# A change to a kernel

A Trainium2 kernel in raw Bass. Each change is traced through the code before it is run; then its result is given, and at the end why.

## The inputs

From the reference program:

~~~python
kernel_name = 'mk_macaron_d1_jaxref_r8_a850a0'
_drawn_inputs = setup_inputs
def setup_inputs(seed: int=0):
    np.random.seed(seed)
    _w = jnp.asarray
    def _L0_attn_setup():
        import jax, jax.numpy as jnp
        import numpy as np
        D_MODEL = 128
        NUM_HEADS = 16
        HEAD_DIM = D_MODEL // NUM_HEADS
        ALPHA = 1.0
        key = jax.random.key(seed)
        ks = jax.random.split(key, 9)
        B, T, D = (2, 256, D_MODEL)
        s = 1.0 / np.sqrt(D)
        inp = {'x': jax.random.normal(ks[0], (B, T, D), dtype=jnp.float32), 'Wq': jax.random.uniform(ks[1], (D, D), jnp.float32, -s, s), 'bq': jax.random.uniform(ks[2], (D,), jnp.float32, -s, s), 'Wk': jax.random.uniform(ks[3], (D, D), jnp.float32, -s, s), 'bk': jax.random.uniform(ks[4], (D,), jnp.float32, -s, s), 'Wv': jax.random.uniform(ks[5], (D, D), jnp.float32, -s, s), 'bv': jax.random.uniform(ks[6], (D,), jnp.float32, -s, s), 'Wo': jax.random.uniform(ks[7], (D, D), jnp.float32, -s, s), 'bo': jax.random.uniform(ks[8], (D,), jnp.float32, -s, s)}
        return inp
    _L0_attn_in = _L0_attn_setup()
    def _L0_ffn_setup():
        import jax, jax.numpy as jnp
        import numpy as np
        B, T, D, E, K = (2, 256, 128, 8, 2)
        H = 2 * D
        key = jax.random.key(seed)
        ks = jax.random.split(key, 5)
        s = 0.02
        return {'x': jax.random.normal(ks[0], (B, T, D), jnp.float32), 'Wr': jax.random.normal(ks[1], (D, E), jnp.float32) * s, 'br': jnp.zeros((E,), jnp.float32), 'W1': jax.random.normal(ks[2], (E, D, H), jnp.float32) * s, 'b1': jnp.zeros((E, H), jnp.float32), 'W2': jax.random.normal(ks[3], (E, H, D), jnp.float32) * s, 'b2': jnp.zeros((E, D), jnp.float32)}
    _L0_ffn_in = _L0_ffn_setup()
    _d = {'L0_attn_x': _L0_attn_in['x'], 'L0_attn_Wq': _L0_attn_in['Wq'], 'L0_attn_bq': _L0_attn_in['bq'], 'L0_attn_Wk': _L0_attn_in['Wk'], 'L0_attn_bk': _L0_attn_in['bk'], 'L0_attn_Wv': _L0_attn_in['Wv'], 'L0_attn_bv': _L0_attn_in['bv'], 'L0_attn_Wo': _L0_attn_in['Wo'], 'L0_attn_bo': _L0_attn_in['bo'], 'L0_ffn_Wr': _L0_ffn_in['Wr'], 'L0_ffn_br': _L0_ffn_in['br'], 'L0_ffn_W1': _L0_ffn_in['W1'], 'L0_ffn_b1': _L0_ffn_in['b1'], 'L0_ffn_W2': _L0_ffn_in['W2'], 'L0_ffn_b2': _L0_ffn_in['b2']}
    _x0 = _d['L0_attn_x']
    _d['L0_attn_x'] = jax.random.normal(jax.random.fold_in(jax.random.key(seed), 1), (32, 256, 128), dtype=_x0.dtype)
    del _x0
    return _d
def setup_inputs(seed=0):
    import zlib
    import numpy as np
    out = dict(_drawn_inputs(seed))
    spreads = {'L0_ffn_br': (0.0, 0.1), 'L0_ffn_b1': (0.0, 0.555), 'L0_ffn_b2': (0.0, 0.1)}
    factors = {'L0_attn_bq': 8.0, 'L0_attn_bk': 8.0}
    for name, (base, spread) in spreads.items():
        noise = np.random.default_rng([zlib.crc32(name.encode()), seed]).standard_normal(out[name].shape)
        drawn = base * np.exp(spread * noise) if base else spread * noise
        out[name] = jnp.asarray(drawn.astype(out[name].dtype))
    for name, factor in factors.items():
        out[name] = (out[name] * factor).astype(out[name].dtype)
    return out
~~~

## The kernel

This version passes the check below. Parts that the changes do not touch are left out, as marked.

~~~python
import concourse.bass as bass
from concourse import mybir
from contextlib import ExitStack
F32 = mybir.dt.float32
F32R = mybir.dt.float32r
BF16 = mybir.dt.bfloat16
ALU = mybir.AluOpType
ACT = mybir.ActivationFunctionType
AX = mybir.AxisListType
P = 128
D = 128
T = 256
B = 32
CH = 512
TT = CH // P
NC = B * T // CH
H, HD = 16, 8
E, HID = 8, 256
EPS = 1e-5
QSCALE = 1.0 / float(HD) ** 0.5
# ... lines 21 to 27 stand in the diff
    return k if k < 2 else 2 * k - 2
def call_ff2(k):
    return 2 * k + 3 if k < NC - 2 else 16 + k
# ... lines 31 to 38 stand in the diff
    for k in range(32):
        if k < HSLOT and there(c + 1):
# ... lines 41 to 62 stand in the diff
                out.append(("seed_x2", c - 1))
            if 3 <= k <= 6:
                out.append(("normalise", c - 1, k - 3))
            if k == 7:
                out.append(("transpose_o", c - 1))
            if k == 8:
                out.append(("project_o", c - 1))
                out.append(("ln_stats", 2, c - 1))
            if k == 9:
                out.append(("ln_apply", 2, c - 1))
            if k == 10:
# ... lines 74 to 82 stand in the diff
        if there(c) and k == 17:
            out.append(("send_max", c))
        if there(c + 1):
# ... lines 86 to 97 left out
        if there(c + 2):
            if k == 24:
                out.append(("ln_stats", 1, c + 2))
            if k == 25:
                out.append(("ln_apply", 1, c + 2))
            if k == 26:
# ... lines 104 to 119 stand in the diff
        def sb(name, shape, dt=F32):
            return ctx.enter_context(nc.sbuf_tensor(name, shape, dt))
        def sem(name):
            return ctx.enter_context(nc.semaphore(name))
        w1_f = sb("w1_f", [P, E * HID])
        w1_hi = sb("w1_hi", [P, E * HID], F32R)
        w1_lo = sb("w1_lo", [P, E * HID], F32R)
# ... lines 127 to 134 stand in the diff
        wv_sb = sb("wv_sb", [P, D])
        wo_sb = sb("wo_sb", [P, D])
        bq_sb = sb("bq_sb", [P, 1])
        bqs_sb = sb("bqs_sb", [P, 1])
        bk_sb = sb("bk_sb", [P, 1])
        bv_bc = sb("bv_bc", [P, D])
# ... lines 141 to 147 stand in the diff
        x1 = sb("x1", [P, 2, TT, D])
        x2 = sb("x2", [P, 2, TT, D])
        y_out = sb("y_out", [P, 2, TT, D])
        stats = sb("stats", [P, 2, TT, 6])
        mv = sb("mv", [P, 2, TT, 2])
# ... lines 153 to 159 stand in the diff
        xf_lo = sb("xf_lo", [P, 2, CH], F32R)
        logit = sb("logit", [P, TT, E])
        top = sb("top", [P, TT])
# ... lines 163 to 182 left out
        mx = sb("mx", [P, TT, H])
# ... lines 184 to 187 left out
        prob = sb("prob", [P, 8, 2, 3, P])
# ... lines 189 to 194 left out
        score_ps = ctx.enter_context(nc.psum_tensor("score_ps", [P, 2, CH], F32))
        o_ps = ctx.enter_context(nc.psum_tensor("o_ps", [P, CH], F32))
        shared_ps = ctx.enter_context(nc.psum_tensor("shared_ps", [P, CH], F32))
# ... lines 198 to 203 stand in the diff
        up_filled = sem("up_filled")
        up_relued = sem("up_relued")
        down_filled = sem("down_filled")
        down_added = sem("down_added")
        stats_done = [sem(f"stats_done{i}") for i in range(2)]
        moments_done = [sem(f"moments_done{i}") for i in range(2)]
# ... lines 210 to 216 stand in the diff
        gates_done = sem("gates_done")
        gate_exp = sem("gate_exp")
        qsplit = sem("qsplit")
        ksplit = sem("ksplit")
        qk_out = sem("qk_out")
        qk_in = sem("qk_in")
        max_filled = sem("max_filled")
        max_taken = sem("max_taken")
        max_step = sem("max_step")
# ... lines 226 to 231 stand in the diff
        held = sem("held")
        x2_seeded = sem("x2_seeded")
        LOADS = 26
        GATE_STEPS, SPLIT_STEPS, MAX_STEPS = 10, 4, 5
        block = ctx.enter_context(nc.Block())
# ... lines 237 to 239 left out
            def count(self, f):
                if self.i is None:
                    return f(0)
                return f(0) + self.i * (f(2) - f(0))
        def phases(eng, body):
# ... lines 245 to 247 left out
                for c in range(LOOP_FROM, LOOP_FROM + 2):
                    body(Phase(c, i))
            for c in range(LOOP_TO, NC + 2):
# ... lines 251 to 257 stand in the diff
            return ph.count(f)
        def call(which, k):
            return call_ff1(k) if which == 1 else call_ff2(k)
        def hold(eng):
            eng.sem_inc(held, 1)
        def ln_count(ph, which, k, per):
            return ph.count(lambda o: per * (k + o if which == 0 else call(which, k + o)))
# ... lines 265 to 275 stand in the diff
                sp.dma_start(st[0][ROWS_QK:64, :, :], rows).then_inc(loaded, 16)
            for st, rows in ((q_st, qrows), (k_st, krows)):
                for i, a in ((0, 1), (1, 0), (1, 1)):
                    sp.dma_start(st[i][64 * a + ROWS_QK:64 * a + 64, :, :], rows).then_inc(loaded, 16)
            for k in range(2):
                sp.dma_start(x_in[:, k, :, :], x_v[k]).then_inc(x_loaded[k], 16)
            def body(ph):
                for s in steps(ph.c):
# ... lines 284 to 305 left out
                    if s[0] == "project_v":
# ... lines 307 to 309 left out
                        for z, part, dup in ((zq, q_part, False), (zk, k_part, True)):
# ... lines 311 to 315 left out
                            else:
                                src = (part[:, 0:3, :], part[:, 0:2, :], part[:, 0:1, :])
                            for (r0, r1), sr in zip(((0, 3), (3, 5), (5, 6)), src):
                                sp.dma_start(z[c % 2, :, r0:r1, :], sr).then_inc(qk_out, 16)
# ... lines 320 to 326 stand in the diff
                            for a in range(2):
                                sp.dma_start(st[c % 2][64 * a:64 * a + ROWS_QK, :, :], zr[a]).then_inc(qk_in, 16)
            phases(sp, body)
            for k in range(2):
                sp.wait_ge(out_stored[k], 16 * NC // 2)
        @block.gpsimd
        def _(pool):
# ... lines 334 to 337 left out
            for st in v_st:
                last = nc.gpsimd.memset(st[:, :, :, HD:HD + 1], 1.0)
            last.then_inc(cleared, 1)
            pool.wait_ge(loaded, 16 * LOADS)
            def body(ph):
                for s in steps(ph.c):
# ... lines 344 to 361 left out
                    if s[0] == "project_k":
# ... lines 363 to 373 left out
                        pool.wait_ge(ksplit, step(2))
                        hold(pool)
                        nc.gpsimd.tensor_copy(k_part[:, 1, :], k_rest[:, :]).then_inc(ksplit, 1)
# ... lines 377 to 387 stand in the diff
                        which, k, t = s[1:]
                        tile = ph.count(lambda o: HSLOT * call(which, k + o) + t)
                        act.wait_ge(up_filled, tile + 1)
                        if HSLOT * call(which, k) + t >= 4:
                            act.wait_ge(down_filled, tile - t % 2 - 2)
# ... lines 393 to 421 stand in the diff
                    if s[0] == "transpose_g":
                        act.wait_ge(shared_filled, shared_count(ph, s))
                        nc.scalar.activation(gates_t[:, :], shared_ps[0:E, :], ACT.Copy).then_inc(shared_emptied, 1)
                    if s[0] == "project_q":
                        c = s[1]
                        act.wait_ge(shared_filled, shared_count(ph, s))
                        if c >= 1:
                            act.wait_ge(qsplit, ph.count(lambda o: SPLIT_STEPS * (c + o)))
                        nc.scalar.activation(q_f[:, :], shared_ps[:, :], ACT.Identity, bias=bqs_sb[:, 0:1],
                                             scale=QSCALE).then_inc(shared_emptied, 1)
# ... lines 432 to 438 left out
                    if s[0] == "send_max":
# ... lines 440 to 443 left out
                        nc.scalar.activation(mx_t[:, :], shared_bf[0:3 * H, 0:CH], ACT.Copy)\
                            .then_inc(shared_emptied, 1)
                    if s[0] == "transpose_o":
                        act.wait_ge(shared_filled, shared_count(ph, s))
                        nc.scalar.activation(o_nt[:, :], shared_ps[:, :], ACT.Copy).then_inc(shared_emptied, 1)
            phases(act, body)
        @block.vector
# ... lines 451 to 467 stand in the diff
                        at = ph.count(lambda o: HSLOT * call(which, k + o) + t)
                        dve.wait_ge(down_filled, at + 1)
                        if e >= 1:
                            dve.wait_ge(down_added, at - 1)
                        elif half == 0:
                            dve.wait_ge(shared_emptied, shared_count(ph, ("bias_down", which, k)))
                        for tt in (2 * half, 2 * half + 1):
                            last = nc.vector.scalar_tensor_tensor(
# ... lines 476 to 479 left out
                    if s[0] == "ln_stats":
# ... lines 481 to 492 left out
                        first = k == 0 and which < 2
# ... lines 494 to 496 left out
                        for tt in range(TT):
                            nc.vector.bn_aggr(mv[:, m, tt, :], stats[:, m, tt, :]).then_inc(moments_done[m], 1)
                    if s[0] == "ln_apply":
                        which, k = s[1], s[2]
                        m = min(which, 1)
                        src = (x1, x_in, x2)[which]
                        dve.wait_ge(rstd_done[m], ln_count(ph, which, k, 1) + 1)
                        dve.wait_ge(moments_done[m], ln_count(ph, which, k, TT) + TT)
# ... lines 505 to 533 stand in the diff
                            dve.wait_ge(gate_step, ph.count(lambda o: GATE_STEPS * call(which, k + o) + j))
# ... lines 535 to 543 stand in the diff
                            .then_inc(gate_step, 1)
                        step(1)
                        nc.vector.tensor_tensor(below[:, :, :], logit[:, :, :],
# ... lines 547 to 603 left out
                    if s[0] == "project_v":
# ... lines 605 to 610 left out
                        for tt in range(TT):
                            last = nc.vector.tensor_tensor(
                                v_st[c % 2][:, tt, :, 0:HD],
                                shared_ps[:, tt * D:(tt + 1) * D].rearrange("p (h d) -> p h d", d=HD),
# ... lines 615 to 632 stand in the diff
                                                mx[:, :, :].rearrange("p t (h a) -> p t a h", a=2), -1.0, None,
                                                ALU.mult).then_inc(max_step, 1)
                        step(1)
                        if c >= 1:
                            dve.wait_ge(shared_filled, shared_count(ph, ("send_max", c - 1)))
# ... lines 638 to 645 left out
                    if s[0] == "normalise":
                        c, tt = s[1], s[2]
# ... lines 648 to 656 left out
                    if s[0] == "project_o":
                        c = s[1]
                        dve.wait_ge(shared_filled, shared_count(ph, s))
                        dve.wait_ge(x2_seeded, ph.count(lambda o: c + o + 1))
                        nc.vector.tensor_tensor(x2[:, c % 2, :, :], shared_ps[:, :].rearrange("p (t d) -> p t d", d=D),
                                                x2[:, c % 2, :, :], ALU.add).then_inc(shared_emptied, 1)
            phases(dve, body)
# ... lines 664 to 670 stand in the diff
                mm(out, hi, x_lo, start=False, stop=False)
                return mm(out, lo, x_hi, start=False, stop=True)
            def body(ph):
                for s in steps(ph.c):
                    if s[0] in SHARED and SHARED_AT[s] > 0:
                        pe.wait_ge(shared_emptied, shared_count(ph, s) - 1)
                    if s[0] == "up":
                        which, k, t = s[1:]
# ... lines 679 to 703 stand in the diff
                        pe.wait_ge(xn_done[m], ln_count(ph, which, k, TT) + TT)
                        for tt in range(TT):
# ... lines 706 to 715 stand in the diff
                        n = call(which, k)
                        pe.wait_ge(gates_done, ph.count(lambda o: call(which, k + o) + 1))
                        hold(pe)
                        for tt in range(TT):
                            last = tr(shared_ps[0:E, tt * P:(tt + 1) * P], gates[:, n % 2, tt, :], id_f[:, :])
                        last.then_inc(shared_filled, 1)
                    if s[0] == "bias_down":
                        for tt in range(TT):
                            last = mm(shared_ps[:, tt * D:(tt + 1) * D], gates_t[:, tt * P:(tt + 1) * P], b2_sb[:, :],
                                      start=True, stop=True)
# ... lines 726 to 756 stand in the diff
                        pe.wait_ge(max_step, ph.count(lambda o: MAX_STEPS * (c + o + 1)))
                        hold(pe)
                        for tt in range(TT):
# ... lines 760 to 783 stand in the diff
                            for j in range(2):
                                for hh in range(4):
                                    h = 4 * g + hh
                                    p = prob[:, h % 8, b, 0:2, :] if j == 0 else prob[:, h % 8, b, 2:3, :]
                                    last = mm(o_ps[32 * hh:32 * hh + 32, b * T + j * P:(b + 1) * T],
                                              v_st[c % 2][:, 2 * b + j, h, :], p, start=j == 0, stop=j == 1)
                        last.then_inc(pv_filled, 1)
                    if s[0] == "normalise":
                        c, tt = s[1], s[2]
                        if tt == 0:
                            pe.wait_ge(o_copied, ph.count(lambda o: 4 * (c + o) + 4))
                        for g in range(4):
                            last = tr(shared_ps[:, g * P:(g + 1) * P], o_t[:, g, tt * P:(tt + 1) * P], id_f[:, :])
                        last.then_inc(shared_filled, 1)
                    if s[0] == "transpose_o":
                        for tt in range(TT):
                            last = tr(shared_ps[:, tt * P:(tt + 1) * P], o_n[:, tt, :], id_f[:, :])
                        last.then_inc(shared_filled, 1)
                    if s[0] == "project_o":
                        for tt in range(TT):
                            last = mm(shared_ps[:, tt * D:(tt + 1) * D], o_nt[:, tt * P:(tt + 1) * P], wo_sb[:, :],
# ... lines 805 to 807 left out
def kernel(L0_attn_x, L0_attn_Wq, L0_attn_bq, L0_attn_Wk, L0_attn_bk, L0_attn_Wv, L0_attn_bv, L0_attn_Wo,
# ... lines 809 to 813 left out
    lay = np.ascontiguousarray
    a = {
        "x": lay(np.asarray(L0_attn_x).reshape(B * T, D)),
        "wq": lay(np.asarray(L0_attn_Wq).T), "bq": lay(np.asarray(L0_attn_bq).reshape(D, 1)),
# ... lines 818 to 824 stand in the diff
        "b2": lay(np.asarray(L0_ffn_b2)),
    }
# ... lines 827 to 839 stand in the diff
    for name, arr in a.items():
        arrays[name + "_dram"] = arr
        args.append(nc.dram_tensor(name + "_dram", arr.shape, mybir.dt.from_np(arr.dtype), kind="ExternalInput").ap())
    for name in ("zq", "zk"):
        args.append(nc.dram_tensor(name, [2, P, PIECES, CH], BF16, kind="Internal").ap())
    args.append(nc.dram_tensor("out_dram", [B * T, D], F32, kind="ExternalOutput").ap())
# ... lines 846 to 848 left out
~~~

## The check

Each version is built for the chip and then run in the instruction-level simulator with its race detector on. The run must end, and the outputs must be finite and agree with the reference within bounds. A version can fail by a data race, a semaphore race, a deadlock, NaN or inf, wrong values, a read of memory that it has not written, or a refusal by the build. The simulator fills memory that was never written with NaN and refuses most reads of bytes that still belong to an earlier tile.

## Change 1, to the kernel above

~~~diff
--- before.py
+++ after.py
@@ -21,7 +21,9 @@
 PIECES = 6
 ROWS_QK = PIECES * HD
 ROWS_A = ROWS_QK + 2
-ROWS_B = ROWS_A + 3
+ROWS_M = ROWS_A + 3
+MASKED = ((0, 128), (0, 64), (64, 64))
+ROWS_B = ROWS_M + 2 * len(MASKED)
 HSLOT = 16
 LOOP_FROM, LOOP_TO = 2, 14
 def call_ff1(k):
@@ -31,8 +33,8 @@
 def steps(c):
     def there(k):
         return 0 <= k < NC
-    att_b = {19: [0], 20: [1], 21: [2], 22: [3, 4], 23: [5], 24: [6], 25: [7, 8], 26: [9], 27: [10],
-             28: [11, 12], 29: [13], 30: [14], 31: [15]}
+    places = [(k, place) for k in range(19, 32) for place in range(3)]
+    exp_at = [places[u * len(places) // (2 * H)] for u in range(2 * H)]
     out = []
     if there(c + 2) and c + 2 >= 2:
         out.append(("load_x", c + 2))
@@ -41,22 +43,30 @@
             out.append(("up", 1, c + 1, k))
         if k >= HSLOT and there(c - 1):
             out.append(("up", 2, c - 1, k - HSLOT))
-        if there(c) and k < H:
-            out.append(("score_max", c, k))
-        if there(c) and k in att_b:
-            out.append(("score_exp", c, att_b[k][0]))
+        def score(place):
+            if there(c) and k < H and place != 1:
+                out.append(("score_max", c, k, place // 2))
+            if there(c) and (k, place) in exp_at:
+                u = exp_at.index((k, place))
+                out.append(("score_exp", c, u // 2, u % 2))
+                if u % 8 == 2 and u > 8:
+                    out.append(("pv", c, u // 8 - 1))
+        down = None
         if k < 2 and there(c - 2):
-            out.append(("down", 2, c - 2, 14 + k))
+            down = ("down", 2, c - 2, 14 + k)
         if 2 <= k < 18 and there(c + 1):
-            out.append(("down", 1, c + 1, k - 2))
+            down = ("down", 1, c + 1, k - 2)
         if k >= 18 and there(c - 1):
-            out.append(("down", 2, c - 1, k - 18))
+            down = ("down", 2, c - 1, k - 18)
+        score(0)
+        if down:
+            out.append(down + (0,))
+        score(1)
+        if down:
+            out.append(down + (1,))
+        score(2)
         if k == 2 and there(c - 2):
             out.append(("store", c - 2))
-        if there(c) and k in att_b and len(att_b[k]) > 1:
-            out.append(("score_exp", c, att_b[k][1]))
-        if there(c) and k in (24, 27, 30):
-            out.append(("pv", c, (k - 24) // 3))
         if there(c - 1):
             if k == 1:
                 out.append(("pv", c - 1, 3))
@@ -74,9 +84,11 @@
                 out.append(("transpose_x", 2, c - 1))
             if k == 11:
                 out.append(("route", 2, c - 1))
-            if k == 13:
+            if k == 12:
+                out.append(("gate", 2, c - 1))
+            if k == 14:
                 out.append(("transpose_g", 2, c - 1))
-            if k == 14:
+            if k == 15:
                 out.append(("bias_down", 2, c - 1))
         if there(c) and k == 16:
             out.append(("split_max", c))
@@ -104,16 +116,18 @@
                 out.append(("transpose_x", 1, c + 2))
             if k == 27:
                 out.append(("route", 1, c + 2))
-            if k == 29:
+            if k == 28:
+                out.append(("gate", 1, c + 2))
+            if k == 30:
                 out.append(("transpose_g", 1, c + 2))
-            if k == 30:
+            if k == 31:
                 out.append(("bias_down", 1, c + 2))
     return out
-SHARED = ("normalise", "transpose_o", "project_o", "transpose_x", "route", "transpose_g", "bias_down",
-          "send_max", "project_q", "project_k", "project_v")
+SHARED = ("normalise", "transpose_o", "project_o", "transpose_x", "route", "gate", "transpose_g",
+          "bias_down", "send_max", "project_q", "project_k", "project_v")
 SHARED_AT = {s: n for n, s in enumerate(s for c in range(-2, NC + 2) for s in steps(c) if s[0] in SHARED)}
 def macaron_kernel(nc, x, wq, bq, wk, bk, wv, bv, wo, bo, wr, br, w1, b1, w2, b2,
-                   ident, ident_b, mask_b, tri, qrows, krows, zq, zk, out):
+                   ident, ident_b, mask, tri, qrows, krows, zq, zk, out):
     x_v = x.rearrange("(c t p) d -> c p t d", t=TT, p=P)
     out_v = out.rearrange("(c t p) d -> c p t d", t=TT, p=P)
     with ExitStack() as ctx:
@@ -127,8 +141,11 @@
         w2_sb = sb("w2_sb", [P, E, 2, D])
         b1_sb = sb("b1_sb", [P, E * 2])
         b2_sb = sb("b2_sb", [E, D])
-        wr_sb = sb("wr_sb", [P, E])
-        br_bc = sb("br_bc", [P, E])
+        wr_f = sb("wr_f", [P, E])
+        wr_hi = sb("wr_hi", [P, P], F32R)
+        wr_lo = sb("wr_lo", [P, P], F32R)
+        br_sb = sb("br_sb", [E, 1])
+        logit_t = sb("logit_t", [E, CH])
         wqk_f = sb("wqk_f", [P, 2, D])
         wqk_hi = sb("wqk_hi", [P, 2, D], F32R)
         wqk_lo = sb("wqk_lo", [P, 2, D], F32R)
@@ -141,7 +158,8 @@
         bo_bc = sb("bo_bc", [P, D])
         id_f = sb("id_f", [P, P])
         id_b = sb("id_b", [P, P], BF16)
-        mask_sb = sb("mask_sb", [P, P], BF16)
+        mask_sb = sb("mask_sb", [P, 2 * P])
+        score_junk = sb("score_junk", [P, 2, 3 * P], BF16)
         tri_sb = sb("tri_sb", [P, E, E])
         minus_half = sb("minus_half", [P, TT])
         x_in = sb("x_in", [P, 2, TT, D])
@@ -153,7 +171,7 @@
         var_eps = sb("var_eps", [P, 2, TT])
         rstd = sb("rstd", [P, 2, TT])
         xn = sb("xn", [P, 2, TT, D])
-        xt = sb("xt", [P, 2, CH])
+        xt = sb("xt", [P, CH])
         xa_hi = sb("xa_hi", [P, CH], F32R)
         xa_lo = sb("xa_lo", [P, CH], F32R)
         xf_hi = sb("xf_hi", [P, 2, CH], F32R)
@@ -198,6 +216,7 @@
         shared_bf = shared_ps[:, :].bitcast(BF16)
         loaded = sem("loaded")
         weights_split = sem("weights_split")
+        rows_cleared = sem("rows_cleared")
         cleared = sem("cleared")
         x_loaded = [sem(f"x_loaded{i}") for i in range(2)]
         out_stored = [sem(f"out_stored{i}") for i in range(2)]
@@ -210,7 +229,8 @@
         var_done = [sem(f"var_done{i}") for i in range(2)]
         rstd_done = [sem(f"rstd_done{i}") for i in range(2)]
         xn_done = [sem(f"xn_done{i}") for i in range(2)]
-        xsplit = [sem(f"xsplit{i}") for i in range(2)]
+        xsplit = sem("xsplit")
+        xf_hi_done = sem("xf_hi_done")
         shared_filled = sem("shared_filled")
         shared_emptied = sem("shared_emptied")
         gate_step = sem("gate_step")
@@ -226,6 +246,7 @@
         max_in = sem("max_in")
         exp_filled = sem("exp_filled")
         exp_done = sem("exp_done")
+        causal_done = sem("causal_done")
         pv_filled = sem("pv_filled")
         o_copied = sem("o_copied")
         rec_done = sem("rec_done")
@@ -251,7 +272,7 @@
                 body(Phase(c))
         def shared_count(ph, s):
             def f(o):
-                at = s[:-1] + (s[-1] + o,) if s[0] in ("transpose_x", "route", "transpose_g", "bias_down", "transpose_o",
+                at = s[:-1] + (s[-1] + o,) if s[0] in ("transpose_x", "route", "gate", "transpose_g", "bias_down", "transpose_o",
                                                        "project_o", "send_max", "project_q", "project_k",
                                                        "project_v") else (s[0], s[1] + o, s[2])
                 return SHARED_AT[at] + 1
@@ -265,11 +286,11 @@
         @block.sync
         def _(sp):
             for dst, src in ((w1_f[:, :], w1), (w2_sb[:, :, :, :], w2), (b1_sb[:, :], b1), (b2_sb[:, :], b2),
-                             (wr_sb[:, :], wr), (br_bc[:, :], br.partition_broadcast(P)),
+                             (wr_f[:, :], wr), (br_sb[:, :], br),
                              (wqk_f[:, 0, :], wq), (wqk_f[:, 1, :], wk), (wv_sb[:, :], wv), (wo_sb[:, :], wo),
                              (bq_sb[:, :], bq), (bk_sb[:, :], bk), (bv_bc[:, :], bv.partition_broadcast(P)),
                              (bo_bc[:, :], bo.partition_broadcast(P)), (id_f[:, :], ident), (id_b[:, :], ident_b),
-                             (mask_sb[:, :], mask_b), (tri_sb[:, :, :].rearrange("p e f -> p (e f)"),
+                             (mask_sb[:, :], mask), (tri_sb[:, :, :].rearrange("p e f -> p (e f)"),
                                                        tri.partition_broadcast(P))):
                 sp.dma_start(dst, src).then_inc(loaded, 16)
             for st, rows in ((q_st, qrows), (k_st, krows)):
@@ -320,7 +341,7 @@
                         sp.wait_ge(qk_out, ph.count(lambda o: 96 * (c + o + 1)))
                         hold(sp)
                         if c >= 2:
-                            sp.wait_ge(exp_filled, ph.count(lambda o: H * (c + o - 1)))
+                            sp.wait_ge(exp_filled, ph.count(lambda o: 2 * H * (c + o - 1)))
                             hold(sp)
                         for z, st in ((zq, q_st), (zk, k_st)):
                             zr = z[c % 2].rearrange("(t a d) r n -> a (d r) t n", a=2, d=HD)
@@ -377,11 +398,19 @@
                         pool.wait_ge(ksplit, step(3))
                         nc.gpsimd.tensor_tensor(k_part[:, 2, :], k_rest[:, :], k_part[:, 1, :], ALU.subtract)\
                             .then_inc(ksplit, 1)
+                    if s[0] == "score_exp":
+                        c, h, b = s[1:]
+                        pool.wait_ge(exp_done, ph.count(lambda o: 2 * H * (c + o) + 2 * h + b + 1))
+                        hold(pool)
+                        diag = prob[:, h % 8, b, 0:3:2, :]
+                        nc.gpsimd.affine_select(out=diag, in_=diag, compare_op=ALU.is_ge, fill=0.0, base=0,
+                                                pattern=[[0, 2], [1, P]], channel_multiplier=-1)\
+                            .then_inc(causal_done, 1)
             phases(pool, body)
         @block.scalar
         def _(act):
             act.wait_ge(loaded, 16 * LOADS)
-            act.wait_ge(weights_split, 5)
+            act.wait_ge(weights_split, 7)
             def body(ph):
                 for s in steps(ph.c):
                     if s[0] == "up":
@@ -393,29 +422,36 @@
                         nc.scalar.activation(hid[:, t % 4, :], up_ps[:, t % 2, :], ACT.Relu,
                                              bias=b1_sb[:, t:t + 1]).then_inc(up_relued, 1)
                     if s[0] == "score_exp":
-                        c, h = s[1], s[2]
-                        act.wait_ge(exp_filled, ph.count(lambda o: H * (c + o) + h + 1))
-                        if h % 4 == 0 and 4 * c + h // 4 >= 2:
+                        c, h, b = s[1:]
+                        act.wait_ge(exp_filled, ph.count(lambda o: 2 * H * (c + o) + 2 * h + b + 1))
+                        if h % 4 == 0 and b == 0 and 4 * c + h // 4 >= 2:
                             act.wait_ge(pv_filled, ph.count(lambda o: 4 * (c + o) + h // 4 - 1))
-                        nc.scalar.activation(prob[:, h % 8, :, :, :].rearrange("p b s n -> p b (s n)"),
-                                             score_ps[:, :, 0:3 * P], ACT.Exp).then_inc(exp_done, 1)
+                        nc.scalar.activation(prob[:, h % 8, b, :, :].rearrange("p s n -> p (s n)"),
+                                             score_ps[:, b, 0:3 * P], ACT.Exp).then_inc(exp_done, 1)
                     if s[0] == "pv":
                         c, g = s[1], s[2]
                         act.wait_ge(pv_filled, ph.count(lambda o: 4 * (c + o) + g + 1))
                         if c >= 1 and g == 0:
                             act.wait_ge(shared_filled, shared_count(ph, ("normalise", c - 1, 3)))
                         nc.scalar.activation(o_t[:, g, :], o_ps[:, :], ACT.Copy).then_inc(o_copied, 1)
-                    if s[0] == "transpose_x":
+                    if s[0] == "transpose_x" and s[1] == 0:
+                        k = s[2]
+                        act.wait_ge(shared_filled, shared_count(ph, s))
+                        if k >= 1:
+                            act.wait_ge(xsplit, ph.count(lambda o: 2 * (k + o)))
+                        nc.scalar.activation(xt[:, :], shared_ps[:, :], ACT.Copy).then_inc(shared_emptied, 1)
+                    if s[0] == "transpose_x" and s[1] > 0:
                         which, k = s[1], s[2]
-                        m = min(which, 1)
+                        n = call(which, k)
                         act.wait_ge(shared_filled, shared_count(ph, s))
-                        if which == 0:
-                            if k >= 1:
-                                act.wait_ge(xsplit[0], ph.count(lambda o: 2 * (k + o)))
-                        elif call(which, k) >= 1:
-                            act.wait_ge(xsplit[1], ph.count(lambda o: 2 * call(which, k + o)))
-                        nc.scalar.activation(xt[:, m, :], shared_ps[:, :], ACT.Copy).then_inc(shared_emptied, 1)
+                        if n >= 2:
+                            act.wait_ge(up_filled, ph.count(lambda o: HSLOT * (call(which, k + o) - 1)))
+                        nc.scalar.activation(xf_hi[:, n % 2, :], shared_ps[:, :], ACT.Copy).then_inc(xf_hi_done, 1)
                     if s[0] == "route":
+                        act.wait_ge(shared_filled, shared_count(ph, s))
+                        nc.scalar.activation(logit_t[:, :], shared_ps[0:E, :], ACT.Identity, bias=br_sb[:, 0:1])\
+                            .then_inc(shared_emptied, 1)
+                    if s[0] == "gate":
                         which, k = s[1], s[2]
                         act.wait_ge(gate_step, ph.count(lambda o: GATE_STEPS * call(which, k + o) + 2))
                         nc.scalar.activation(expd[:, :, :], below[:, :, :], ACT.Exp).then_inc(gate_exp, 1)
@@ -451,17 +487,25 @@
         def _(dve):
             dve.wait_ge(loaded, 16 * LOADS)
             w1_hi_f, w1_hi_r = w1_hi[:, :].bitcast(F32), w1_hi[:, :]
+            nc.vector.memset(wr_hi[:, :].bitcast(F32), 0.0).then_inc(rows_cleared, 1)
+            nc.vector.memset(wr_lo[:, :].bitcast(F32), 0.0).then_inc(rows_cleared, 1)
             nc.vector.tensor_copy(w1_hi_r, w1_f[:, :]).then_inc(weights_split, 1)
             nc.vector.tensor_copy(wqk_hi[:, :, :], wqk_f[:, :, :]).then_inc(weights_split, 1)
             nc.vector.tensor_scalar(bqs_sb[:, :], bq_sb[:, :], QSCALE, None, ALU.mult).then_inc(weights_split, 1)
-            dve.wait_ge(weights_split, 2)
+            dve.wait_ge(rows_cleared, 2)
+            nc.vector.tensor_copy(wr_hi[:, 0:E], wr_f[:, :]).then_inc(weights_split, 1)
+            dve.wait_ge(weights_split, 4)
+            nc.vector.tensor_tensor(wr_lo[:, 0:E], wr_f[:, :], wr_hi[:, 0:E].bitcast(F32), ALU.subtract)\
+                .then_inc(weights_split, 1)
             nc.vector.tensor_tensor(w1_lo[:, :], w1_f[:, :], w1_hi_f, ALU.subtract).then_inc(weights_split, 1)
             nc.vector.tensor_tensor(wqk_lo[:, :, :], wqk_f[:, :, :], wqk_hi[:, :, :].bitcast(F32), ALU.subtract)\
                 .then_inc(weights_split, 1)
             def body(ph):
                 for s in steps(ph.c):
                     if s[0] == "down":
-                        which, k, t = s[1:]
+                        which, k, t, part = s[1:]
+                        if part == 0:
+                            continue
                         e, half = t // 2, t % 2
                         n = call(which, k)
                         acc = x1 if which == 1 else y_out
@@ -505,29 +549,27 @@
                         if which == 0 and k >= 1:
                             dve.wait_ge(shared_filled, shared_count(ph, ("transpose_x", 0, k - 1)))
                         elif which == 2 or which == 1 and k >= 1:
-                            dve.wait_ge(xsplit[1], ph.count(lambda o: 2 * call(which, k + o)))
+                            dve.wait_ge(xf_hi_done, ph.count(lambda o: call(which, k + o)))
                         for tt in range(TT):
                             nc.vector.tensor_scalar(xn[:, m, tt, :], src[:, k % 2, tt, :], mv[:, m, tt, 0:1],
                                                     rstd[:, m, tt:tt + 1], ALU.subtract, ALU.mult)\
                                 .then_inc(xn_done[m], 1)
-                    if s[0] == "transpose_x":
+                    if s[0] == "transpose_x" and s[1] == 0:
+                        k = s[2]
+                        dve.wait_ge(shared_emptied, shared_count(ph, s))
+                        if k >= 1:
+                            dve.wait_ge(shared_filled, shared_count(ph, ("project_k", k - 1)))
+                        nc.vector.tensor_copy(xa_hi[:, :], xt[:, :]).then_inc(xsplit, 1)
+                        dve.wait_ge(xsplit, ph.count(lambda o: 2 * (k + o) + 1))
+                        nc.vector.tensor_tensor(xa_lo[:, :], xt[:, :], xa_hi[:, :].bitcast(F32), ALU.subtract)\
+                            .then_inc(xsplit, 1)
+                    if s[0] == "transpose_x" and s[1] > 0:
                         which, k = s[1], s[2]
-                        m = min(which, 1)
-                        dve.wait_ge(shared_emptied, shared_count(ph, s))
-                        if which == 0:
-                            hi, lo = xa_hi[:, :], xa_lo[:, :]
-                            if k >= 1:
-                                dve.wait_ge(shared_filled, shared_count(ph, ("project_k", k - 1)))
-                        else:
-                            n = call(which, k)
-                            hi, lo = xf_hi[:, n % 2, :], xf_lo[:, n % 2, :]
-                            if n >= 2:
-                                dve.wait_ge(up_filled, ph.count(lambda o: HSLOT * (call(which, k + o) - 1)))
-                        nc.vector.tensor_copy(hi, xt[:, m, :]).then_inc(xsplit[m], 1)
-                        dve.wait_ge(xsplit[m], ln_count(ph, which, k, 2) + 1)
-                        nc.vector.tensor_tensor(lo, xt[:, m, :], hi.bitcast(F32), ALU.subtract)\
-                            .then_inc(xsplit[m], 1)
-                    if s[0] == "route":
+                        n = call(which, k)
+                        dve.wait_ge(xf_hi_done, ph.count(lambda o: call(which, k + o) + 1))
+                        nc.vector.tensor_tensor(xf_lo[:, n % 2, :], shared_ps[:, :], xf_hi[:, n % 2, :].bitcast(F32),
+                                                ALU.subtract).then_inc(shared_emptied, 1)
+                    if s[0] == "gate":
                         which, k = s[1], s[2]
                         n = call(which, k)
                         def step(j):
@@ -535,9 +577,7 @@
                         dve.wait_ge(shared_filled, shared_count(ph, s))
                         if n >= 1:
                             dve.wait_ge(gate_exp, ph.count(lambda o: call(which, k + o)))
-                        nc.vector.tensor_tensor(logit[:, :, :],
-                                                shared_ps[:, 0:TT * E].rearrange("p (t e) -> p t e", e=E),
-                                                br_bc[:, :].unsqueeze(1).broadcast_to([P, TT, E]), ALU.add)\
+                        nc.vector.tensor_copy(logit[:, :, :], shared_ps[:, 0:TT * E].rearrange("p (t e) -> p t e", e=E))\
                             .then_inc(shared_emptied, 1)
                         dve.wait_ge(shared_emptied, shared_count(ph, s))
                         nc.vector.tensor_reduce(out=top[:, :], in_=logit[:, :, :], op=ALU.max, axis=AX.X)\
@@ -615,18 +655,25 @@
                                 bv_bc[:, :].rearrange("p (h d) -> p h d", d=HD), ALU.add)
                         last.then_inc(shared_emptied, 1)
                     if s[0] == "score_max":
-                        c, h = s[1], s[2]
-                        dve.wait_ge(max_filled, ph.count(lambda o: H * (c + o) + h + 1))
-                        if c >= 1 and h == 0:
+                        c, h, b = s[1:]
+                        dve.wait_ge(max_filled, ph.count(lambda o: 2 * H * (c + o) + 2 * h + b + 1))
+                        if c >= 1 and h == 0 and b == 0:
                             dve.wait_ge(max_step, ph.count(lambda o: MAX_STEPS * (c + o - 1) + 1))
-                        nc.vector.tensor_reduce(out=mx[:, 1::2, h], in_=score_ps[:, :, P:3 * P], op=ALU.max, axis=AX.X)
-                        nc.vector.tensor_reduce(out=mx[:, 0::2, h], in_=score_ps[:, :, 0:P], op=ALU.max, axis=AX.X)\
-                            .then_inc(max_taken, 1)
+                        if c + h >= 1:
+                            dve.wait_ge(max_taken, ph.count(lambda o: 2 * H * (c + o) + 2 * h + b - 1))
+                        hold(dve)
+                        for i, cols in ((0, slice(0, P)), (1, slice(P, 3 * P))):
+                            width = cols.stop - cols.start
+                            last = nc.vector.tensor_tensor_reduce(
+                                out=score_junk[:, b, cols], in0=score_ps[:, b, cols], in1=mask_sb[:, 2 * P - width:],
+                                scale=1.0, scalar=-3e38, op0=ALU.add, op1=ALU.max,
+                                accum_out=mx[:, 2 * b + i, h:h + 1])
+                        last.then_inc(max_taken, 1)
                     if s[0] == "split_max":
                         c = s[1]
                         def step(j):
                             dve.wait_ge(max_step, ph.count(lambda o: MAX_STEPS * (c + o) + j))
-                        dve.wait_ge(max_taken, ph.count(lambda o: H * (c + o) + H))
+                        dve.wait_ge(max_taken, ph.count(lambda o: 2 * H * (c + o + 1)))
                         flat = neg_mx[:, :, :, :].rearrange("p t a h -> p t (a h)")
                         rest = mx_rest[:, :].rearrange("p (t h) -> p t h", h=H)
                         nc.vector.tensor_scalar(neg_mx[:, :, :, :],
@@ -664,7 +711,7 @@
         @block.tensor
         def _(pe):
             pe.wait_ge(loaded, 16 * LOADS)
-            pe.wait_ge(weights_split, 5)
+            pe.wait_ge(weights_split, 7)
             mm, tr = nc.tensor.matmul, nc.tensor.transpose
             def three(out, hi, lo, x_hi, x_lo):
                 mm(out, hi, x_hi, start=True, stop=False)
@@ -679,25 +726,26 @@
                         n = call(which, k)
                         tile = ph.count(lambda o: HSLOT * call(which, k + o) + t)
                         if t == 0:
-                            pe.wait_ge(xsplit[1], ph.count(lambda o: 2 * call(which, k + o) + 2))
+                            pe.wait_ge(shared_emptied, shared_count(ph, ("transpose_x", which, k)))
                         if HSLOT * n + t >= 2:
                             pe.wait_ge(up_relued, tile - 1)
                         w = slice(t * P, (t + 1) * P)
                         three(up_ps[:, t % 2, :], w1_hi[:, w], w1_lo[:, w], xf_hi[:, n % 2, :], xf_lo[:, n % 2, :])\
                             .then_inc(up_filled, 1)
                     if s[0] == "down":
-                        which, k, t = s[1:]
+                        which, k, t, part = s[1:]
                         e, half = t // 2, t % 2
                         at = ph.count(lambda o: HSLOT * call(which, k + o) + t)
-                        if half == 0:
+                        if half == 0 and part == 0:
                             pe.wait_ge(up_relued, at + 2)
-                        if HSLOT * call(which, k) + t >= 2:
+                        if part == 0 and HSLOT * call(which, k) + t >= 2:
                             pe.wait_ge(down_added, at - 1)
-                        for tt in (2 * half, 2 * half + 1):
+                        for tt in (2 * half + part,):
                             for j in range(2):
                                 last = mm(down_ps[:, half, tt % 2, :], hid[:, (2 * e + j) % 4, tt * P:(tt + 1) * P],
                                           w2_sb[:, e, j, :], start=j == 0, stop=j == 1)
-                        last.then_inc(down_filled, 1)
+                        if part == 1:
+                            last.then_inc(down_filled, 1)
                     if s[0] == "transpose_x":
                         which, k = s[1], s[2]
                         m = min(which, 1)
@@ -706,10 +754,14 @@
                             last = tr(shared_ps[:, tt * P:(tt + 1) * P], xn[:, m, tt, :], id_f[:, :])
                         last.then_inc(shared_filled, 1)
                     if s[0] == "route":
-                        pe.wait_ge(shared_emptied, shared_count(ph, ("transpose_x", s[1], s[2])))
-                        for tt in range(TT):
-                            last = mm(shared_ps[:, tt * E:(tt + 1) * E], xt[:, 1, tt * P:(tt + 1) * P], wr_sb[:, :],
-                                      start=True, stop=True)
+                        n = call(s[1], s[2])
+                        three(shared_ps[:, :], wr_hi[:, :], wr_lo[:, :], xf_hi[:, n % 2, :], xf_lo[:, n % 2, :])\
+                            .then_inc(shared_filled, 1)
+                    if s[0] == "gate":
+                        hold(pe)
+                        for tt in range(TT):
+                            last = tr(shared_ps[:, tt * E:(tt + 1) * E], logit_t[:, tt * P:(tt + 1) * P],
+                                      id_f[0:E, 0:E])
                         last.then_inc(shared_filled, 1)
                     if s[0] == "transpose_g":
                         which, k = s[1], s[2]
@@ -726,31 +778,29 @@
                         last.then_inc(shared_filled, 1)
                     if s[0] in ("project_q", "project_k"):
                         c, j = s[1], int(s[0] == "project_k")
-                        pe.wait_ge(xsplit[0], ph.count(lambda o: 2 * (c + o) + 2))
+                        pe.wait_ge(xsplit, ph.count(lambda o: 2 * (c + o) + 2))
                         three(shared_ps[:, :], wqk_hi[:, j, :], wqk_lo[:, j, :], xa_hi[:, :], xa_lo[:, :])\
                             .then_inc(shared_filled, 1)
                     if s[0] == "project_v":
                         for tt in range(TT):
-                            last = mm(shared_ps[:, tt * D:(tt + 1) * D], xt[:, 0, tt * P:(tt + 1) * P], wv_sb[:, :],
+                            last = mm(shared_ps[:, tt * D:(tt + 1) * D], xt[:, tt * P:(tt + 1) * P], wv_sb[:, :],
                                       start=True, stop=True)
                         last.then_inc(shared_filled, 1)
                     if s[0] == "score_max":
-                        c, h = s[1], s[2]
+                        c, h, b = s[1:]
                         if h == 0:
-                            pe.wait_ge(qk_in, ph.count(lambda o: 64 * (c + o + 1)))
+                            if b == 0:
+                                pe.wait_ge(qk_in, ph.count(lambda o: 64 * (c + o + 1)))
                             if c >= 1:
-                                pe.wait_ge(exp_done, ph.count(lambda o: H * (c + o)))
+                                pe.wait_ge(exp_done, ph.count(lambda o: 2 * H * (c + o) - 1 + b))
                         else:
-                            pe.wait_ge(max_taken, ph.count(lambda o: H * (c + o) + h))
+                            pe.wait_ge(max_taken, ph.count(lambda o: 2 * H * (c + o) + 2 * h + b - 1))
                         rows = slice(64 * (h % 2), 64 * (h % 2) + ROWS_A)
                         q, k = q_st[c % 2], k_st[c % 2]
-                        for b in range(2):
-                            i0 = b * T
-                            for i, cols in ((0, slice(0, P)), (1, slice(P, 3 * P))):
-                                mm(score_ps[:, b, cols], q[rows, h // 2, i0 + i * P:i0 + (i + 1) * P],
-                                   k[rows, h // 2, i0:i0 + (i + 1) * P], start=True, stop=False)
-                                last = mm(score_ps[:, b, cols.stop - P:cols.stop], id_b[:, :], mask_sb[:, :],
-                                          start=False, stop=True)
+                        for i, cols in ((0, slice(0, P)), (1, slice(P, 3 * P))):
+                            i0 = b * T + i * P
+                            last = mm(score_ps[:, b, cols], q[rows, h // 2, i0:i0 + P],
+                                      k[rows, h // 2, b * T:i0 + P], start=True, stop=True)
                         last.then_inc(max_filled, 1)
                     if s[0] == "send_max":
                         c = s[1]
@@ -760,24 +810,23 @@
                             last = tr(shared_bf[0:3 * H, tt * P:(tt + 1) * P], mx_part[:, tt, :, :], id_b[:, :])
                         last.then_inc(shared_filled, 1)
                     if s[0] == "score_exp":
-                        c, h = s[1], s[2]
+                        c, h, b = s[1:]
                         if h == 0:
-                            pe.wait_ge(max_in, ph.count(lambda o: 96 * (c + o + 1)))
-                            pe.wait_ge(max_taken, ph.count(lambda o: H * (c + o) + H))
+                            if b == 0:
+                                pe.wait_ge(max_in, ph.count(lambda o: 96 * (c + o + 1)))
+                                pe.wait_ge(max_taken, ph.count(lambda o: 2 * H * (c + o + 1)))
                         else:
-                            pe.wait_ge(exp_done, ph.count(lambda o: H * (c + o) + h))
+                            pe.wait_ge(exp_done, ph.count(lambda o: 2 * H * (c + o) + 2 * h + b - 1))
                         rows = slice(64 * (h % 2), 64 * (h % 2) + ROWS_B)
                         q, k = q_st[c % 2], k_st[c % 2]
-                        for b in range(2):
-                            for j, cols in ((0, slice(0, 2 * P)), (1, slice(2 * P, 3 * P))):
-                                mm(score_ps[:, b, cols], k[rows, h // 2, b * T + j * P:b * T + (j + 1) * P],
-                                   q[rows, h // 2, b * T + j * P:(b + 1) * T], start=True, stop=False)
-                                last = mm(score_ps[:, b, cols.start:cols.start + P], mask_sb[:, :], id_b[:, :],
-                                          start=False, stop=True)
+                        for j, cols in ((0, slice(0, 2 * P)), (1, slice(2 * P, 3 * P))):
+                            j0 = b * T + j * P
+                            last = mm(score_ps[:, b, cols], k[rows, h // 2, j0:j0 + P],
+                                      q[rows, h // 2, j0:(b + 1) * T], start=True, stop=True)
                         last.then_inc(exp_filled, 1)
                     if s[0] == "pv":
                         c, g = s[1], s[2]
-                        pe.wait_ge(exp_done, ph.count(lambda o: H * (c + o) + 4 * g + 4))
+                        pe.wait_ge(causal_done, ph.count(lambda o: 2 * H * (c + o) + 8 * g + 8))
                         if 4 * c + g >= 1:
                             pe.wait_ge(o_copied, ph.count(lambda o: 4 * (c + o) + g))
                         for b in range(2):
@@ -818,7 +867,7 @@
         "wk": lay(np.asarray(L0_attn_Wk).T), "bk": lay(np.asarray(L0_attn_bk).reshape(D, 1)),
         "wv": lay(np.asarray(L0_attn_Wv).T), "bv": lay(np.asarray(L0_attn_bv)),
         "wo": lay(np.asarray(L0_attn_Wo).T), "bo": lay(np.asarray(L0_attn_bo)),
-        "wr": lay(np.asarray(L0_ffn_Wr)), "br": lay(np.asarray(L0_ffn_br)),
+        "wr": lay(np.asarray(L0_ffn_Wr)), "br": lay(np.asarray(L0_ffn_br).reshape(E, 1)),
         "w1": lay(np.asarray(L0_ffn_W1).transpose(1, 0, 2).reshape(D, E * HID)),
         "b1": lay(np.asarray(L0_ffn_b1).reshape(E * 2, P).T),
         "w2": lay(np.asarray(L0_ffn_W2).reshape(E, 2, P, D).transpose(2, 0, 1, 3)),
@@ -827,13 +876,17 @@
     bf = ml_dtypes.bfloat16
     a["ident"] = np.eye(P, dtype=np.float32)
     a["ident_b"] = np.eye(P, dtype=bf)
-    a["mask_b"] = np.triu(np.full((P, P), -1e30, np.float32), 1).astype(bf)
+    a["mask"] = np.concatenate([np.zeros((P, P), np.float32), np.triu(np.full((P, P), -1e30, np.float32), 1)], 1)
     a["tri"] = np.tril(np.ones((E, E), np.float32), -1).reshape(E * E)
     pos = np.tile(np.arange(T, dtype=np.float32), 2)
     rows_q = np.zeros((64 - ROWS_QK, H // 2, CH), np.float32)
     rows_k = np.zeros((64 - ROWS_QK, H // 2, CH), np.float32)
     rows_q[0], rows_q[1] = 1.0, -pos
     rows_k[0], rows_k[1:5] = pos, 1.0
+    masks = [(block * P + first, length) for block in range(2) for first, length in MASKED]
+    for r, (first, length) in enumerate(masks, ROWS_M - ROWS_QK):
+        rows_q[r] = (pos >= first) & (pos < first + length // 2)
+        rows_k[r] = np.where((pos >= first + length // 2) & (pos < first + length), -1e30, 0.0)
     a["qrows"], a["krows"] = rows_q.astype(bf), rows_k.astype(bf)
     nc = bacc.Bacc("TRN2", target_bir_lowering=False, num_devices=1)
     arrays, args = {}, []
~~~

### Trace

1. Hunks in order.
   - Constants: `ROWS_M` = 48+2+3 = 53, `ROWS_B` = 53+6 = 59.
   - `steps`: `score_max` and `score_exp` become per-batch units, `down` is split into two parts, `gate` is new, and `transpose_g`/`bias_down` come one k later.
   - Buffers: `wr_f`, `wr_hi`, `wr_lo`, `br_sb`, `logit_t`, `score_junk`; fp32 `mask_sb`; single `xt`.
   - Semaphores: `rows_cleared`, `xf_hi_done`, `causal_done`, scalar `xsplit`.
   - SP: changed load list, and the `exp_filled` wait scaled to 2H.
   - Pool: `affine_select` on `prob`.
   - ACT: per-batch exp, `xf_hi` straight from PSUM, `route` evacuation, `gate` exp.
   - DVE: weight split, `down` at part 1, `xf_lo`, `gate` copy, `tensor_tensor_reduce`.
   - PE: split `down`, padded `route`, `gate` transposes, mask matmuls removed.
   - Host: `br` as [E,1], fp32 mask, mask rows.

2. Mask rows. `rows_q[0]`, `rows_q[1]` and `rows_k[0]`, `rows_k[1:5]` fill offsets 0..4, and the loop starts at `ROWS_M - ROWS_QK` = 5 and ends at 10. The arrays have 16 rows, so offsets fit, and both a=0 and a=1 loads carry them. The upper half ends at 64+59 = 123 partitions. For (0,128), queries 0..63 meet keys 64..127 with -1e30; (0,64) and (64,64) do the same inside each half. What stays unmasked in the future is inside 32-wide diagonal blocks. For queries in block 1 against keys in block 0, the block-1 rows of `rows_k` are 0, so valid pairs are untouched.

3. Can exp overflow in those 32-wide blocks? The position term is key minus query, at most 31. q and k entries have spread about 0.7, so the scaled dot of eight has spread about 1.4; the subtracted row maximum is at least the diagonal score. Exponents stay around 31 plus a modest amount, well under 88. The later select writes 0 there.

4. Select orientation. `prob` has keys on partitions and queries along n. Slots 0 and 2 are the diagonal blocks (`0:3:2`). The predicate is `-p + n >= 0` with pattern `[[0, 2], [1, P]]`: query at or after key is kept. The operand is SBUF on Pool, so the PSUM restriction is not touched.

5. Row maximum. `mask_sb[:, 2 * P - width:]` gives columns 128..255 for i=0 (triangle) and 0..255 for i=1 (zeros, then triangle). The accumulator goes to `mx[:, 2 * b + i, h:h + 1]`, the same cells that `1::2` and `0::2` addressed. One PSUM input and one SBUF input is within the Trainium skill's PSUM rule for VectorE. Score matmuls there use only `ROWS_A` = 50 rows, so the -1e30 rows do not enter twice.

6. `score_ps` banks. Each b owns 2 KiB. For (h,b), PE waits `max_taken` ≥ 32c+2h+b-1, the count after (h-1,b). At c=1,h=0: `exp_done` ≥ 31 for b=0 and ≥ 32 for b=1, exactly (15,0) and (15,1) of chunk 0. In exp, h=1,b=0 waits 32c+1 and b=1 waits 32c+2. At h=0, `max_taken` ≥ 32(c+1) releases both banks. No `start=False` matmul remains across the column ranges. Bank conflicts are excluded.

7. Is `score_junk` a write-write hazard on DVE? (h,b) waits `max_taken` ≥ 32c+2h+b-1, the earlier use of the same half; at c=0,h=0 there is no earlier one. The two instructions of one step take columns 0..127 and 128..383. Old `mx` readers are covered by the `max_step` wait at h=0,b=0, and `split_max` waits 32(c+1).

8. Exp schedule. 13×3 = 39 places serve 32 units, with `u*39//32` distinct. `pv` follows u=10, 18, 26. `pv` g=0 needs `causal_done` 8, units 0..7, all earlier. ACT at h=8 (u=16) waits `pv_filled` 4c+1, issued at u=10; h=12 (u=24) waits 4c+2, issued at u=18. h=4 waits 4c, from `pv` 3 at k=1. Since `pv` waits on `causal_done`, Pool is finished with a slot before ACT reuses it. All waits point backwards in the step order.

9. `down`. For t=0: part 0 waits `up_relued` at+2 and, from tile 2, `down_added` at-1; part 1 follows on PE and raises `down_filled`. Each part does start then stop before the other opens, so the second start's clearing of the bank bits loses nothing. DVE skips part 0 and reads both at part 1. ACT at t=4 waits `down_filled` tile-2, tiles 0 and 1, emitted at k=2 and 3: no cycle.

10. `transpose_x`, which>0. ACT reads `shared_ps` and raises `xf_hi_done`; DVE waits call+1, writes `xf_lo`, and raises `shared_emptied` once. ACT's read thus precedes the single release. Removed wait: DVE's `up_filled` guard on reuse. ACT now holds it (`HSLOT * (call - 1)`), and DVE inherits it through `xf_hi_done`. `up` t=0 waits for that release, so both parts exist. Calls run 0,1,2,3(ff2 0),4, matching the counter. `ln_apply` waits `xf_hi_done` ≥ call, which implies PE finished the previous reading of `xn`.

11. `xt` single. `ACT` waits `xsplit` ≥ 2k and this chunk's `shared_filled`; PE raised that after `project_v` of k-1, and matmuls complete in program order. Readers of the former `xt[:,1]` were `route` and the split, both rewritten.

12. `route` and `gate`. `route` waits count-1, the transpose's release. ACT writes `logit_t` and releases; `gate` waits count-1, the route's release. Next `logit_t` write follows `shared_filled` of a later `route`, after the `gate` transposes. Each SHARED step printed has one release: ACT for `route`, DVE for `gate`. `shared_count` lists `gate` in its first form. A [8,128] input with `id_f[0:E, 0:E]` gives [128,8]. ACT's gate exp waits `gate_step` +2, raised by DVE independently of it.

13. Weights. `rows_cleared` 2 precedes the `wr_hi` copy; counts are w1_hi 1, wqk_hi 2, bqs 3, wr_hi 4, wr_lo 5, w1_lo 6, wqk_lo 7. `wr_lo` waits 4; PE and ACT wait 7. Would the builder object to the fp32 memset view under an F32R operand? Zero is exact in either form, the used columns are written as F32R, and the Trainium skill does not say more. Columns 8..127 are defined zeros.

14. Loads: 18 in the list plus 8 for rows = 26 = `LOADS`. `exp_filled` ≥ 32(c-1) covers all units through c-2 before `q_st[c % 2]` is refilled. `bias_down` at k=15 precedes `down` at k=18, and k=31 precedes the next k=2. Consumers of `bias_down` and several gate lines are left out, so they are not judged. SBUF growth is a few KiB.

15. Weighing: no printed line yields a missing wait or a wrong index. The riskiest new access is Pool's in-place edit of `prob` between ACT and PE; `pe.wait_ge(causal_done, ... 8 * g + 8)` closes it. Residual risk is a builder rule on the F32R memset or an unseen line with an old count. A pass is expected.

Verdict before the run: it passes the check (chance of passing: 83 in 100).

### Result

The version passed the check.

## Why change 1 passed

A near version failed with a data race:

~~~text
RaceCondition: Single-core race (core 0)
WRITE(score_junk) without proper synchronization with prior op WRITE(score_junk) which is DVE instruction #116, but this WRITE is only synchronized with DVE instructions through #114.
Prior Instruction I-2941 : DVE TENSOR_TENSOR_REDUCE_ADD_MAX out=[dt.bfloat16@score_junk_set:[[256, 128], [1, 128]], dt.float32@mx_set:[[64, 128], [1, 1]]] in=[dt.float32@score_ps_set:[[1024, 128], [1, 128]], dt.float32@mask_sb_set+128:[[256, 128], [1, 128]], -300000000000000000000000000000000000000, 1] isa_opcode=174 verify=True op_name=TENSOR_TENSOR_REDUCE_ADD_MAX rd1_en=True subdim=0 shape=CustomDveShape.TTSS imm2=0.0 row=1 perf_max=0 stateful=False 
[cut]
~~~

From that version to this one:

~~~diff
--- before.py
+++ after.py
@@ -160,5 +160,5 @@
         id_b = sb("id_b", [P, P], BF16)
         mask_sb = sb("mask_sb", [P, 2 * P])
-        score_junk = sb("score_junk", [P, 2 * P], BF16)
+        score_junk = sb("score_junk", [P, 2, 3 * P], BF16)
         tri_sb = sb("tri_sb", [P, E, E])
         minus_half = sb("minus_half", [P, TT])
@@ -660,9 +660,11 @@
                         if c >= 1 and h == 0 and b == 0:
                             dve.wait_ge(max_step, ph.count(lambda o: MAX_STEPS * (c + o - 1) + 1))
+                        if c + h >= 1:
+                            dve.wait_ge(max_taken, ph.count(lambda o: 2 * H * (c + o) + 2 * h + b - 1))
                         hold(dve)
                         for i, cols in ((0, slice(0, P)), (1, slice(P, 3 * P))):
                             width = cols.stop - cols.start
                             last = nc.vector.tensor_tensor_reduce(
-                                out=score_junk[:, 0:width], in0=score_ps[:, b, cols], in1=mask_sb[:, 2 * P - width:],
+                                out=score_junk[:, b, cols], in0=score_ps[:, b, cols], in1=mask_sb[:, 2 * P - width:],
                                 scale=1.0, scalar=-3e38, op0=ALU.add, op1=ALU.max,
                                 accum_out=mx[:, 2 * b + i, h:h + 1])
@@ -757,4 +759,5 @@
                             .then_inc(shared_filled, 1)
                     if s[0] == "gate":
+                        hold(pe)
                         for tt in range(TT):
                             last = tr(shared_ps[:, tt * E:(tt + 1) * E], logit_t[:, tt * P:(tt + 1) * P],
~~~

The easiest place to break is the discarded full-size output of `tensor_tensor_reduce`. Nobody reads `score_junk`, yet every unit writes it twice, and the checker tracks those writes.

In the near version both instructions of a unit wrote `score_junk[:, 0:width]`: columns 0..127 for i=0, then 0..255 for i=1, with no wait between them. The message names a prior DVE write 128 columns wide that reads `mask_sb_set+128`, so it is an i=0 instruction. It is #116, while the later write is synchronized only through #114. The later instruction is not printed; it is likely i=1 of the same unit.

Here `out=score_junk[:, b, cols]` separates the two: columns 0..127 and 128..383 of half b. Reuse of a half is closed by `dve.wait_ge(max_taken, ... 2 * h + b - 1)`. Unit (h-1, b) raises the count to 2H·c + 2(h-1) + b + 1, which is the same number. At c ≥ 1, h = 0 it is the matching half of h = 15 in the chunk before. At c = 0, h = 0 each half is fresh, so `if c + h >= 1` skips nothing needed.

The deciding rule comes from the message: two DVE writes of the same bytes need synchronization, and queue order did not count as such. The simulator pass settles nothing about the chip.

The trace in hindsight. Step 7 decided it: it asked about write against write on `score_junk` and closed it with the column split and the `max_taken` wait, both recounted correctly. Step 3 is false where it says "the scaled dot of eight has spread about 1.4". With entries of spread 0.7 the unscaled dot has about 0.49·√8 ≈ 1.4; after `QSCALE` = 1/√8 it is about 0.5. The margin below 88 only grows. The result settles step 13's doubt whether the build takes the fp32 memset view of an F32R tensor: it does. Steps 12 and 14 left unprinted gate and `bias_down` lines unjudged, and step 15 kept that as residual risk.

To carry over. When a reduction is replaced by an instruction that also writes a full-size scratch output, check every pair of writes to that scratch, within one unit and between units, for separate bytes or a semaphore wait or an explicit drain, even if nobody reads it and one engine does all the writing.
